# A change to a kernel

A Trainium2 kernel in raw Bass. Each change is traced through the code before it is run; then its result is given, and at the end why.

## The inputs

The reference program's inputs, by name, type and shape:

~~~text
x: float32 [1250, 1024]
src: int32 [20000]
dst: int32 [20000]
L0_gnn_ln_in_g: float32 [1024]
L0_gnn_ln_in_b: float32 [1024]
L0_gnn_W1: float32 [1024, 512]
L0_gnn_b1: float32 [512]
L0_gnn_W2: float32 [512, 256]
L0_gnn_b2: float32 [256]
L0_gnn_layer_Wa: float32 [3, 256, 256]
L0_gnn_layer_ba: float32 [3, 256]
L0_gnn_layer_Wb: float32 [3, 256, 256]
L0_gnn_layer_bb: float32 [3, 256]
L0_gnn_layer_ng: float32 [3, 256]
L0_gnn_layer_nb: float32 [3, 256]
L0_gnn_Wd1: float32 [256, 512]
L0_gnn_bd1: float32 [512]
L0_gnn_Wd2: float32 [512, 1024]
L0_gnn_bd2: float32 [1024]
L0_gnn_out_g: float32 [1024]
L0_gnn_out_b: float32 [1024]
L1_gnn_W_self0: float32 [1024, 1024]
L1_gnn_W_neigh0: float32 [1024, 1024]
L1_gnn_b0: float32 [1024]
L1_gnn_W_self1: float32 [1024, 1024]
L1_gnn_W_neigh1: float32 [1024, 1024]
L1_gnn_b1: float32 [1024]
~~~

## The kernel

This version passes the check below. Parts that the changes do not touch are left out, as marked.

~~~python
import concourse.bass as bass
from concourse import mybir
ALU = mybir.AluOpType
ACT = mybir.ActivationFunctionType
AX = mybir.AxisListType
F32 = mybir.dt.float32
F32R = mybir.dt.float32r
BF16 = mybir.dt.bfloat16
F16 = mybir.dt.float16
I32 = mybir.dt.int32
N, E = 1250, 20000
D, H, B, LAYERS = 1024, 512, 256, 3
NT = 125
T = N // NT
EC = 125
C = E // EC
PAIRS = T // 2
KD, KH, KB = D // 128, H // 128, B // 128
CH = 418
NCH = -(-N // CH)
NW = CH * NCH
EPS = 1e-5
HALVES = ((0, 0), (0, 1), (1, 0))
EXACT_COUNTS = 2 ** 12
EP = 80
DW = 50
WINDOWS = N // DW
KEYS = DW * T
GROUP = 2 * NT // DW
STATIC = 7
VISITS = STATIC + 1
# ... lines 32 to 34 left out
class Map:
    def __init__(self, nc, start):
        self.nc, self.at = nc, start
    def __call__(self, name, shape, dt):
        size = 2 if dt in (BF16, F16) else 4
        for n in shape[1:]:
            size *= n
        t = self.nc.alloc_sbuf_tensor_at(name, list(shape), dt, offset=self.at)
        self.at += -(-size // 32) * 32
        return t
def newton_rstd(dve, done, count, rstd, var_eps, root, scratch):
    dve.reciprocal(rstd, root).then_inc(done, 1)
    dve.wait_ge(done, count + 1)
    dve.tensor_tensor(scratch, rstd, rstd, ALU.mult).then_inc(done, 1)
    dve.wait_ge(done, count + 2)
    dve.tensor_tensor(scratch, scratch, var_eps, ALU.mult).then_inc(done, 1)
    dve.wait_ge(done, count + 3)
    dve.tensor_scalar(scratch, scratch, -0.5, 1.5, ALU.mult, ALU.add).then_inc(done, 1)
    dve.wait_ge(done, count + 4)
    dve.tensor_tensor(rstd, rstd, scratch, ALU.mult).then_inc(done, 1)
    dve.wait_ge(done, count + 5)
# ... lines 56 to 73 left out
def graph_block(nc, block, sem, io, s):
    RING, HT, NE = 12, T // 2, NT + 1
    dst_in, src_in, table_in, visit_in, consts_in = (sem("dst_in"), sem("src_in"), sem("table_in"),
        sem("visit_in"), sem("consts_in"))
    x_in = [sem("x_in0"), sem("x_in1")]
    w_in, w_hi, w_ready = [sem("gw_in0"), sem("gw_in1")], sem("gw_hi"), sem("gw_ready")
# ... lines 80 to 85 left out
    hot_ready, hot_free = sem("hot_ready"), sem("hot_free")
    more_visit, more_picked, more_picks, more_tab, more_ready, more_free = (sem("more_visit"), sem("more_picked"),
        sem("more_picks"), sem("more_tab"), sem("more_ready"), sem("more_free"))
    counts_out = sem("counts_out")
    stat_step, var_ready, root_ready, norm_step, norm_ready = (sem("stat_step"), sem("var_ready"), sem("root_ready"),
        sem("norm_step"), sem("norm_ready"))
    xhat_ready, xhat_read, xt_affine, xt_hi, xt_split = (sem("xhat_ready"), sem("xhat_read"), sem("xt_affine"),
        sem("xt_hi"), sem("xt_split"))
    z1_mm, z1_relu, z1_hi, z1_split = sem("z1_mm"), sem("z1_relu"), sem("z1_hi"), sem("z1_split")
    at_stored, eye_added = [sem("at_stored0"), sem("at_stored1")], sem("eye_added")
    padded, places_set = sem("padded"), sem("places_set")
    at = Map(nc, s.work_at)
# ... lines 98 to 100 left out
    hot_keys = at("hot_keys", [128, RING, KEYS], BF16)
    hot_src = at("hot_src", [128, RING, 128], BF16)
    z1_f32 = at("z1_f32", [128, KH, 2 * NE], F32)
    assert at.at <= s.ring_at, at.at - s.ring_at
    at = Map(nc, s.ring_at + 8192)
    more_keys = at("more_keys", [128, GROUP, KEYS], BF16)
    more_src = at("more_src", [128, GROUP, 128], BF16)
    offsets = at("offsets", [128, 2, WINDOWS, VISITS], F32)
    assert at.at <= s.stage_at
    at = Map(nc, s.stage_at)
# ... lines 111 to 113 left out
    tab = at("tab", [128, 2, WINDOWS, VISITS], F32)
# ... lines 115 to 121 left out
    var_eps, root, rstd, shift, scratch = [at(n, [128, 2], F32) for n in ("var_eps", "root", "rstd", "shift", "scratch")]
    trips_i = at("trips_i", [128, PAIRS], I32)
    iota = at("iota", [128, KEYS], F16)
    assert at.at <= nc.sbuf_usable_end, at.at - nc.sbuf_usable_end
    at = Map(nc, s.wide_at)
    w_f32 = [at(f"w_f32_{n}", [128, 1024], F32) for n in range(KD // 2 + 1)]
# ... lines 128 to 134 left out
    cols = at("range_cols", [128, 2], F32)
# ... lines 136 to 138 left out
    assert at.at <= s.wide_at + 8 * NW * KH
    ps_counts, ps_x, ps_z1 = s.banks[0:GROUP], s.banks[5:7], [s.banks[b] for b in (7, 5, 6, 7)]
    def node_cols(p, n=2):
        return slice(2 * p * NT, 2 * p * NT + n * NT)
    def rows_slot(p, u):
        return 1 if u else 2 * (p % 2)
    def tile_halves(p):
# ... lines 146 to 151 stand in the diff
        sp.dma_start(src_i[0:EP, :, :].rearrange("p j e -> p (j e)"), io["src_chunks"]).then_inc(src_in, 16)
        sp.dma_start(visit_ids[0:1, :, :].rearrange("p g v -> p (g v)"), io["visit_ids"]).then_inc(visit_in, 16)
        sp.dma_start(iota[:, :], io["iota"]).then_inc(visit_in, 16)
# ... lines 155 to 161 left out
        def load_rows(p):
            for u in range(2):
                sp.wait_ge(xhat_ready, 2 * p + u - 1)
                t = 2 * p + u
                sp.dma_start(x_rows[u][:, :], io["x"][t * NT:t * NT + 128, :]).then_inc(x_in[u], 16)
        load_rows(1)
        for p in range(PAIRS):
            if p + 2 < PAIRS:
                load_rows(p + 2)
            sp.wait_ge(counts_out, 2 * GROUP * (p + 1))
            if p >= 2:
# ... lines 173 to 178 stand in the diff
        def take_root(p):
            act.wait_ge(var_ready, p + 1)
            act.activation(root[0:NT, :], var_eps[0:NT, :], ACT.Sqrt).then_inc(root_ready, 1)
        def normalize(p, u):
            t = 2 * p + u
            act.wait_ge(norm_ready, p + 1)
            act.wait_ge(x_in[u], 16 * (p + 1))
            if p > 0:
                act.wait_ge(xhat_read, t - 1)
            act.activation(xhat[u][0:NT, :], x_rows[u][0:NT, :], ACT.Identity, bias=shift[0:NT, u:u + 1],
                           scale=rstd[0:NT, u:u + 1]).then_inc(xhat_ready, 1)
        def affine(p, u):
# ... lines 191 to 194 left out
            for k in range(KD):
                act.activation(xt_f32[:, k, :], ps_x[k // 4][:, (k % 4) * NT:(k % 4 + 1) * NT], ACT.Identity,
                               bias=s.ln_gb[:, 1, k:k + 1], scale=s.ln_gb[:, 0, k:k + 1]).then_inc(xt_affine, 1)
# ... lines 198 to 301 left out
    def _(dve):
# ... lines 303 to 306 left out
        def statistics(p):
# ... lines 308 to 314 left out
            dve.tensor_scalar(var_eps[0:NT, :], mean_var[0:NT, :, 1], EPS, None, ALU.add).then_inc(var_ready, 1)
        def normalizer(p):
            dve.wait_ge(var_ready, p + 1)
            dve.wait_ge(root_ready, p + 1)
            newton_rstd(dve, norm_step, 5 * p, rstd[0:NT, :], var_eps[0:NT, :], root[0:NT, :], scratch[0:NT, :])
# ... lines 320 to 330 stand in the diff
            with dve.Fori(first_trip, last_trip) as trip:
                dve.tensor_scalar(visits[0:EP, own], visits[0:EP, own], 1.0, None, ALU.add).then_inc(more_visit, 1)
                dve.wait_ge(more_visit, trip)
                dve.tensor_scalar(more_pick[0:EP, 0, :], visits[0:EP, own], chunk_ids[0:EP, 0:1], None, ALU.is_equal)
                dve.tensor_scalar(more_pick[0:EP, 1, :], visits[0:EP, own], chunk_ids[0:EP, 1:2], None, ALU.is_equal)\
# ... lines 336 to 432 left out
        for p in range(PAIRS):
            for j in range(GROUP):
# ... lines 435 to 443 left out
                if p == 0:
# ... lines 445 to 448 left out
                    if j == 3:
# ... lines 450 to 455 stand in the diff
            for j in range(GROUP):
                visit(n, GROUP * p + j, STATIC - 1)
                n += 1
            if p + 2 < PAIRS:
# ... lines 460 to 468 left out
    def _(pe):
        def turn_norm(p, u):
            t = 2 * p + u
            pe.wait_ge(xhat_ready, t + 1)
            if t > 0:
                pe.wait_ge(xt_affine, KD * t)
            if p + u > 1:
                pe.wait_ge(z1_relu, KH * (p + u - 1) - 1)
            for k in range(KD):
                mm = pe.transpose(ps_x[k // 4][:, (k % 4) * NT:(k % 4 + 1) * NT],
# ... lines 479 to 487 stand in the diff
            for q in range(2):
                for j in range(2):
                    mm = pe.matmul(out[0:EC, q * width:(q + 1) * width], keys[q][0:EP, j, :], chosen(j),
                                   start=(j == 0), stop=(j == 1))
            return mm
        def more(p, first_trip, last_trip):
            with pe.Fori(first_trip, last_trip) as trip:
# ... lines 495 to 499 left out
                for j in range(GROUP):
                    mm = pe.matmul(ps_counts[j][:, 0:KEYS], more_src[0:EC, j, :], more_keys[0:EC, j, :],
                                   start=False, stop=False)
                mm.then_inc(more_free, 1)
        def dense(p):
# ... lines 505 to 507 left out
            own = slice(p % 2, p % 2 + 2)
# ... lines 509 to 560 left out
def encoder_block(nc, block, sem, io, s):
    w_in, w_hi, w_ready, w_free = sem("w_in"), sem("w_hi"), sem("w_ready"), sem("w_free")
    wd_in = [sem(f"wd_in{k}") for k in range(3)]
    wd_hi, wd_ready = sem("wd_hi"), sem("wd_ready")
# ... lines 565 to 567 left out
    z_mm, z_out, z_hi, z_split = sem("z_mm"), sem("z_out"), sem("z_hi"), sem("z_split")
    g_mm, g_hi, g_lo = sem("g_mm"), sem("g_hi"), sem("g_lo")
    b_mm, b_added, b_step, b_root, b_norm = (sem("b_mm"), sem("b_added"), sem("b_step"), sem("b_root"),
        sem("b_norm"))
    b_stats, b_var = sem("b_stats"), sem("b_var")
    t_mm, t_out, h_added, h_hi, h_ready = sem("t_mm"), sem("t_out"), sem("h_added"), sem("h_hi"), sem("h_ready")
    x_copied, x_summed = sem("x_copied"), sem("x_summed")
    at = Map(nc, s.stage_at)
    w_f32 = at("w_f32", [128, 1024], F32)
# ... lines 577 to 583 left out
    deg_parts = nc.alloc_sbuf_tensor_at("deg_parts", [128, T, NT], F32, offset=at.at)
    degrees = nc.alloc_sbuf_tensor_at("degrees", [128, NT], F32, offset=at.at + 4 * T * 128)
    zb = at("zb", [128, T, B], F32)
    assert at.at <= nc.sbuf_usable_end, at.at - nc.sbuf_usable_end
    at = Map(nc, s.work_at)
    ht = at("ht", [128, 2, KB, NW], F32R)
    zt = at("zt", [128, 2, KB, NW], F32R)
    gn = at("gn", [128, 2, T, B], F32R)
# ... lines 592 to 597 stand in the diff
    UNITS = UNIT_B1 + LAYERS - 1
    SLOT = [0, 1, 0, 1, 0]
    FREED = [0, 0, 1, 2, 3]
    ZC = KB * NCH
    TILES = [0] + [min(T, (c + 1) * CH // NT) for c in range(NCH)]
    GROUPS = list(zip(TILES, TILES[1:]))
    ROOTS = len(GROUPS)
    assert GROUPS == [(0, 3), (3, 6), (6, 10)]
# ... lines 606 to 709 left out
        def roots(i, group):
            lo, hi = GROUPS[group]
            act.wait_ge(b_var, ROOTS * i + group + 1)
            act.activation(b_rt[0:NT, lo:hi], b_ve[0:NT, lo:hi], ACT.Sqrt).then_inc(b_root, 1)
# ... lines 714 to 797 left out
        def normalize(i, group):
            lo, hi = GROUPS[group]
            dve.wait_ge(b_var, ROOTS * i + group + 1)
            dve.wait_ge(b_root, ROOTS * i + group + 1)
            newton_rstd(dve, b_step, (T + 5 * ROOTS) * i + hi + 5 * group, b_rs[0:NT, lo:hi], b_ve[0:NT, lo:hi],
                        b_rt[0:NT, lo:hi], b_scr[0:NT, lo:hi])
            for t in range(lo, hi):
                dve.tensor_scalar(zb[0:NT, t, :], zb[0:NT, t, :], b_mv[0:NT, t, 0:1], b_rs[0:NT, t:t + 1],
                                  ALU.subtract, ALU.mult).then_inc(b_norm, 1)
# ... lines 807 to 871 left out
    def _(pe):
# ... lines 873 to 913 left out
        def turn(i, lo, hi):
            for t in range(lo, hi):
                pe.wait_ge(b_norm, T * i + t + 1)
                if t >= 2:
                    pe.wait_ge(t_out, KB * (T * i + t - 1))
                for k in range(KB):
                    mm = pe.transpose(ps_t[t % 2][:, k * NT:(k + 1) * NT], zb[0:NT, t, k * 128:(k + 1) * 128],
                                      s.ident[0:NT, 0:NT])
                mm.then_inc(t_mm, 1)
# ... lines 923 to 932 left out
        def layer(i, last):
# ... lines 934 to 947 left out
            if last:
                last_dense(0)
                turn(i, 6, T)
                for c in range(1, NCH):
# ... lines 952 to 954 left out
            turn(i, 6, T)
            next_g(i, 6, T)
# ... lines 957 to 965 stand in the diff
                       lambda h, k: s.wide[:, h, k, cols], KH)
            mm.then_inc(z_mm, 1)
        pe.wait_ge(z_mm, ZC)
        pe.sem_inc(w_free, 1)
        pe.wait_ge(deg_summed, 1)
        pe.transpose(ps_t[1][0:NT, 0:T], degrees[0:T, :], s.ident[0:T, 0:T]).then_inc(deg_turned, 1)
        pe.wait_ge(w_ready, UNIT_WA + 1)
# ... lines 973 to 985 left out
def decoder_block(nc, block, sem, io, s):
    x_in, y_in, row_in = s.dx_in, s.dy_in, s.row_in
    y_mm, y_added, z1_ready, z2_ready = sem("y_mm"), sem("y_added"), sem("z1_ready"), sem("z2_ready")
    mean_ready, sq_ready = [[sem(f"dec_{n}{j}") for j in range(2)] for n in ("mean_ready", "sq_ready")]
    root_ready, rstd_step = sem("dec_root_ready"), sem("dec_rstd_step")
    const_set, shift_ready, x2_ready = sem("const_set"), sem("shift_ready"), sem("x2_ready")
# ... lines 992 to 999 stand in the diff
    z_sum = [at(f"z_sum{u}", [128, 1], F32) for u in range(2)]
    minus_mean = [[at(f"dec_minus_mean{j}{u}", [128, 1], F32) for u in range(2)] for j in range(2)]
# ... lines 1002 to 1014 stand in the diff
            sp.wait_ge(z1_ready, t - 1)
            sp.wait_ge(sq_ready[0], t - 1)
            sp.dma_start(y[t % 2][:, :], io["x_bd"][t * NT:t * NT + 128, :]).then_inc(y_in[t % 2], 16)
        def load_x(t):
            if t >= 3:
                sp.wait_ge(z2_ready, t - 2)
            sp.dma_start(xo[t % 3][:, :], io["x_ob"][t * NT:t * NT + 128, :]).then_inc(x_in[t % 3], 16)
# ... lines 1022 to 1027 stand in the diff
            if t >= 3:
                store(t - 3)
        for layer in range(2):
            sp.dma_start(s.sage_bias[:, layer, :], io["sage_b"][layer:layer + 1, :].to_broadcast([128, D]))\
              .then_inc(s.bias_in, 16)
        for t in range(T - 3, T):
            store(t)
# ... lines 1035 to 1040 stand in the diff
            pool.memset(x2[u][:, :], 0.0).then_inc(const_set, 1)
        for u in range(2):
            pool.dma_start(w_f32[u][:, :], io["w_neigh"][0, 0, u]).then_inc(wn_in[u], 16)
        for k in range(KD):
            u = k % 2
            pool.wait_ge(z2_ready, k + 1)
            pool.wait_ge(wn_in[u], 16 * (k // 2) + 16)
            hi, lo = [s.w_neigh[:, h, k * 512:(k + 1) * 512] for h in range(2)]
            pool.tensor_copy(hi, w_f32[u][:, :]).then_inc(wn_hi, 1)
            pool.wait_ge(wn_hi, k + 1)
            pool.tensor_tensor(lo, w_f32[u][:, :], raw(hi), ALU.subtract).then_inc(wn_ready, 1)
# ... lines 1052 to 1173 stand in the diff
                          s.rows[u][0:NT, k * 128:(k + 1) * 128], s.ident[0:NT, 0:NT])
    mm.then_inc(s.turned, 1)
def sage_block(nc, block, sem, io, s):
    rows_in, bias_in, rows, b_rows = s.rows_in, s.bias_in, s.rows, s.sage_bias
    turned, ht_ready, st_hi, st_ready, h_used = (s.turned, sem("ht_ready"), sem("st_hi"),
        sem("st_ready"), sem("h_used"))
# ... lines 1180 to 1184 left out
    res_in = [sem("res_in0"), sem("res_in1")]
    w_in, w_hi, w_ready = [sem("sw_in0"), sem("sw_in1")], sem("sw_hi"), sem("sw_ready")
# ... lines 1187 to 1195 stand in the diff
    res = [at(f"res{u}", [128, 2, 512], F32) for u in range(2)]
    f_st = at("f_st", [128, 2, 6], F32)
# ... lines 1198 to 1205 stand in the diff
    def counted(phase):
        return T * phase, T * ((phase + 1) // 2), T * (phase // 2)
    @block.sync
    def _(sp):
        for landed, count in s.x2_landed:
            sp.wait_ge(landed, count)
        def load_rows(i, u):
            sp.wait_ge(o_out[u], 16 * (HF + 2) + 16 * i)
            sp.dma_start(rows[u][:, :], io["h1_dram"][bass.ds(2 * i + u, 1), :, :].rearrange("a p d -> (a p) d"))\
              .then_inc(rows_in[u], 16)
        def load_counts(phase, i, u):
# ... lines 1217 to 1222 left out
            if l == 1:
                if hf == 0:
                    sp.wait_ge(o_out[u], 16 * (T + 1) + 16 * i)
                else:
                    sp.wait_ge(o_out[u], 16 * (T + 1) + 16 * HF)
                    sp.wait_ge(f_normed, 2 * t + 2)
                sp.dma_start(res[u][:, 0, :], io["x2_dram"][bass.ds(t, 1), :, 512 * hf:512 * hf + 512]
                             .rearrange("a p d -> (a p) d")).then_inc(res_in[u], 16)
# ... lines 1231 to 1236 stand in the diff
                    for u in range(2):
                        sp.wait_ge(turned, 2 * i + u - 1)
                        load_rows(i, u)
            if agg:
                with sp.Fori(0, HF - 1) as i:
# ... lines 1242 to 1245 left out
                        load_rows(0, u)
                for u in range(2):
# ... lines 1248 to 1253 stand in the diff
            if phase == 0:
                continue
            w = io["w_self" if agg else "w_neigh"]
            to = s.w_self if agg else s.w_neigh
            for u in range(2):
                pool.dma_start(w_f32[u][:, :], w[l, hf, u]).then_inc(w_in[u], 16)
            if phase >= 2:
                pool.wait_ge(h_used, T * (phase - 1) + 2)
            for k in range(KD):
# ... lines 1263 to 1266 left out
                pool.tensor_copy(hi, w_f32[u][:, :]).then_inc(w_hi, 1)
                pool.wait_ge(w_hi, c + 1)
                pool.tensor_tensor(lo, w_f32[u][:, :], raw(hi), ALU.subtract).then_inc(w_ready, 1)
                pool.wait_ge(w_ready, c + 1)
# ... lines 1271 to 1280 stand in the diff
        for u in range(2):
            if phase + 1 < len(PHASES):
                stage(phase + 1, 0, u)
            tile(phase, HF - 1, u)
    @block.scalar
    def _(act):
        def stage(phase, i, u):
            n0, g0, o0 = counted(phase)
            t = 2 * i + u
            cols = bass.ds(t * NT, NT)
            if phase == 4:
                act.wait_ge(turned, t + 1)
                carry_waits(act, s.carried)
                for b in range(2):
                    act.activation(ht[:, 4 * b:4 * b + 4, cols],
                                   ps_t[b][:, 0:4 * NT].rearrange("p (k n) -> p k n", k=4), ACT.Copy)\
                       .then_inc(ht_ready, 1)
                act.wait_ge(ht_ready, 2 * t + 3)
            act.wait_ge(h_used, n0 + t + 1)
            carry_waits(act, s.carried)
            act.activation(st[u][:, 0, :, :], ht[:, :, cols], ACT.Copy).then_inc(st_hi, 1)
        def tile(phase, i, u):
            l, hf, agg = PHASES[phase]
            n0, g0, o0 = counted(phase)
            t = 2 * i + u
            whole = bass.ds(t, 1)
            if not agg:
                act.wait_ge(h_used, n0 + t + 3)
                carry_waits(act, s.carried)
                act.activation(g[0:NT, 0, bass.ds(t, 1), :].rearrange("p a n -> p (a n)"), ps_g[u][0:NT, :],
                               ACT.Copy).then_inc(g_hi, 1)
            elif l == 0:
                act.wait_ge(o_done, o0 + t + 3)
                act.activation(o[u][0:NT, :], o[u][0:NT, :], ACT.Relu).then_inc(o_relu, 1)
                act.wait_ge(o_relu, o0 + t + 1)
                act.dma_start(io["h1_dram"][whole, :, 512 * hf:512 * hf + 512].rearrange("a p d -> (a p) d"), o[u][:, :])\
                   .then_inc(o_out[u], 16)
            elif hf == 0:
                act.wait_ge(o_done, o0 + t + 3)
                act.dma_start(io["y_dram"][whole, :, :].rearrange("a p d -> (a p) d"), o[u][:, :]).then_inc(o_out[u], 16)
            else:
                act.wait_ge(f_var, t + 1)
                act.activation(f_rt[0:NT, :], f_ve[0:NT, :], ACT.Sqrt).then_inc(f_root, 1)
                act.wait_ge(f_norm, t + 1)
                for h, y in enumerate((res[u][0:NT, 1, :], o[u][0:NT, :])):
                    act.activation(rows[u][0:NT, 512 * h:512 * h + 512], y, ACT.Identity, bias=f_sh[u][0:NT, :],
                                   scale=f_rs[u][0:NT, :]).then_inc(f_normed, 1)
# ... lines 1328 to 1339 stand in the diff
    @block.vector
    def _(dve):
        def stage(phase, i, u):
            n0, g0, o0 = counted(phase)
            t = 2 * i + u
            dve.wait_ge(st_hi, n0 + t + 1)
            dve.tensor_tensor(st[u][:, 1, :, :], ht[:, :, bass.ds(t * NT, NT)], raw(st[u][:, 0, :, :]),
                              ALU.subtract).then_inc(st_ready, 1)
        def tile(phase, i, u):
# ... lines 1349 to 1367 left out
            dve.scalar_tensor_tensor(out=o[u][0:NT, :], in0=ps_a[u][0:NT, :], scalar=s.deg_inv[0:NT, bass.ds(t, 1)],
                                     in1=o[u][0:NT, :], op0=ALU.mult, op1=ALU.add).then_inc(o_done, 1)
            if l == 1 and hf == 1:
# ... lines 1371 to 1374 left out
                dve.wait_ge(f_root, t + 1)
                newton_rstd(dve, f_step, 8 * t + 3, f_rs[u][0:NT, :], f_ve[0:NT, :], f_rt[0:NT, :], f_sc[0:NT, :])
# ... lines 1377 to 1385 stand in the diff
        def turn(i, u):
            t = 2 * i + u
            pe.wait_ge(rows_in[u], 16 * i + 16)
            pe.wait_ge(ht_ready, 2 * t + 1)
            turn_rows(pe, s, u)
        def product(out, u, w):
            for k in range(KD):
                for p, (a, b) in enumerate(HALVES):
                    mm = pe.matmul(out, st[u][:, a, k, :], w[:, b, k * 512:(k + 1) * 512],
                                   start=(k == 0 and p == 0), stop=(k == KD - 1 and p == 2))
            return mm
        def tile(phase, i, u):
            l, hf, agg = PHASES[phase]
            n0, g0, o0 = counted(phase)
            t = 2 * i + u
            pe.wait_ge(st_ready, n0 + t + 1)
            if not agg:
                pe.wait_ge(g_lo, g0 + t + 1)
                product(ps_g[u][0:NT, :], u, s.w_neigh).then_inc(h_used, 1)
                return
            pe.wait_ge(o_done, o0 + t + 1)
            product(ps_self[u][0:NT, :], u, s.w_self).then_inc(h_used, 1)
            pe.wait_ge(g_lo, g0 + 2)
            pe.wait_ge(a_in[u], 16 * (HF * (o0 // T) + i) + 16)
            def products(cast):
                for k in range(T):
                    for h in range(2):
                        mm = pe.matmul(ps_a[u][0:NT, :], cast(a_st[u][0:NT, k, :]), cast(g[0:NT, h, k, :]),
                                       start=(k == 0 and h == 0), stop=(k == T - 1 and h == 1))
                mm.then_inc(o_mm, 1)
# ... lines 1416 to 1422 stand in the diff
                        turn(i + 1, u)
            for u in range(2):
# ... lines 1425 to 1432 stand in the diff
                pe.wait_ge(w_ready, KD * phase)
# ... lines 1434 to 1436 left out
def places(nc):
    s = Places()
    at = Map(nc, -(-nc.sbuf_base // 32) * 32)
    s.ident = at("ident", [128, 128], F32)
# ... lines 1441 to 1446 left out
    s.wide = at("wide", [128, 2, KH, NW], F32R)
    s.at_at = at.at
    s.at_ = at("a_turned", [128, T, NW], F32R)
    s.work_at = at.at
    at.at += 2 * KD * NW * 4
# ... lines 1452 to 1455 left out
    at = Map(nc, s.g_at + 2 * T * 512 * 4)
    s.w_self = at("w_self", [128, 2, KD * 512], F32R)
    s.w_neigh = at("w_neigh", [128, 2, KD * 512], F32R)
# ... lines 1459 to 1470 stand in the diff
    s.dy_in = [nc.alloc_semaphore(f"dy_in{u}") for u in range(2)]
    s.row_in = nc.alloc_semaphore("row_in")
    s.rows_in = [nc.alloc_semaphore(f"rows_in{u}") for u in range(2)]
    s.bias_in = nc.alloc_semaphore("bias_in")
    s.turned = nc.alloc_semaphore("turned")
    s.carried = nc.alloc_semaphore("carried")
    s.banks = [nc.alloc_psum_tensor(f"bank{b}", [128, 512], F32) for b in range(8)]
    return s
def layout(inputs):
# ... lines 1480 to 1482 left out
    def cols(v):
# ... lines 1484 to 1494 left out
    out = {
# ... lines 1496 to 1507 left out
        "w_units": np.concatenate([
# ... lines 1509 to 1511 left out
            + [pair(g["layer_Wb"][i], g["layer_Wa"][i + 1] if i + 1 < LAYERS else empty) for i in range(1, LAYERS)]),
# ... lines 1513 to 1517 left out
        "ln_gb": np.stack([cols(g["ln_in_g"]), cols(g["ln_in_b"])], 1),
    }
# ... lines 1520 to 1527 stand in the diff
    import numpy as np
# ... lines 1529 to 1531 left out
    io = {name: nc.dram_tensor(name, a.shape, mybir.dt.from_np(a.dtype), kind="ExternalInput").ap()
          for name, a in arrays.items()}
    for name, shape in (("at_dram", (T, 128, T, NT)), ("x2_dram", (T, 128, D)), ("h1_dram", (T, 128, D)),
                        ("x_bd", (N + 128 - NT, D)), ("x_ob", (N + 128 - NT, D)),
                        ("y_dram", (T, 128, 512))):
        io[name] = nc.dram_tensor(name, shape, F32, kind="Internal").ap()
    io["out"] = nc.dram_tensor("out", (N, D), F32, kind="ExternalOutput").ap()
# ... lines 1539 to 1541 left out
~~~

## The check

Each version is built for the chip and then run in the instruction-level simulator with its race detector on. The run must end, and the outputs must be finite and agree with the reference within bounds. A version can fail by a data race, a semaphore race, a deadlock, NaN or inf, wrong values, a read of memory that it has not written, or a refusal by the build. The simulator fills memory that was never written with NaN and refuses most reads of bytes that still belong to an earlier tile.

## Change 1, to the kernel above

~~~diff
--- before.py
+++ after.py
@@ -146,6 +146,13 @@
         return [(0, 2 * p), (1, 2 * p + 1)] if p % 2 == 0 else [(1, 2 * p), (0, 2 * p + 1)]
     def window_visits(p):
         return slice(p * GROUP, (p + 1) * GROUP)
+    def visit_place(p, i):
+        n = GROUP * STATIC * p + i
+        if p > 0 and i < GROUP:
+            return more_src, more_keys, i, n - GROUP + 1
+        in_ring = [m for m in range(n + 1) if m < GROUP * STATIC or m % (GROUP * STATIC) >= GROUP]
+        r = len(in_ring) - 1
+        return hot_src, hot_keys, r % RING, in_ring[r - RING] + 1 if r >= RING else 0
     @block.sync
     def _(sp):
         sp.dma_start(dst_i[0:EP, :, :].rearrange("p j e -> p (j e)"), io["dst_chunks"]).then_inc(dst_in, 16)
@@ -173,6 +180,9 @@
                 sp.wait_ge(eye_added, 2 * (p - 1))
             for t in (2 * p, 2 * p + 1):
                 sp.dma_start(io["at_dram"][t, :, :, :], raw(s.at_[:, :, t * NT:(t + 1) * NT])).then_inc(at_stored[p % 2], 16)
+        s.rows_normed, s.turns_read = (xhat_ready, 2 * PAIRS), (xhat_read, 2 * PAIRS)
+        s.counts_read, s.dense_read = (counts_out, 2 * GROUP * PAIRS), (z1_relu, KH * PAIRS)
+        s.z1_filled, s.wide_padded, s.w2_split = z1_split, (padded, 3), (w_ready, KD // 2 + 1)
         s.at_landed = [(at_stored[u], 32 * ((PAIRS + 1 - u) // 2)) for u in range(2)]
     @block.scalar
     def _(act):
@@ -320,11 +330,11 @@
             dve.scalar_tensor_tensor(out=shift[0:NT, :], in0=mean_var[0:NT, :, 0], scalar=-1.0, in1=rstd[0:NT, :],
                                      op0=ALU.mult, op1=ALU.mult).then_inc(norm_ready, 1)
         def visit(n, g, v):
-            slot = n % RING
-            if n >= RING:
-                dve.wait_ge(hot_free, n - RING + 1)
-            dve.tensor_scalar(hot_src[0:EC, slot, 0:NT], iota[0:EC, 0:NT], tab[0:EC, 1, g, v:v + 1], None, ALU.is_equal)
-            dve.tensor_scalar(hot_keys[0:EC, slot, :], iota[0:EC, :], tab[0:EC, 0, g, v:v + 1], None, ALU.is_equal)\
+            place_src, place_keys, slot, freed = visit_place(n // (GROUP * STATIC), n % (GROUP * STATIC))
+            if freed:
+                dve.wait_ge(hot_free, freed)
+            dve.tensor_scalar(place_src[0:EC, slot, 0:NT], iota[0:EC, 0:NT], tab[0:EC, 1, g, v:v + 1], None, ALU.is_equal)
+            dve.tensor_scalar(place_keys[0:EC, slot, :], iota[0:EC, :], tab[0:EC, 0, g, v:v + 1], None, ALU.is_equal)\
                .then_inc(hot_ready, 1)
         def more(p, first_trip, last_trip):
             own = window_visits(p)
@@ -450,6 +460,8 @@
                         normalizer(1)
             if p == 0:
                 dve.wait_ge(trips_known, PAIRS + 1)
+            if p > 0:
+                dve.wait_ge(hot_free, GROUP * STATIC * p + GROUP)
             last_trip = dve.value_load(trips_i[0:1, p:p + 1], min_val=p + 2, max_val=(C - STATIC) * (p + 1) + 1)
             more(p, first_trip, last_trip)
             first_trip = last_trip
@@ -479,9 +491,9 @@
                                   xhat[u][0:NT, k * 128:(k + 1) * 128], s.ident[0:NT, 0:NT])
             mm.then_inc(xhat_read, 1)
         def count(n, j, start, stop):
-            slot = n % RING
+            place_src, place_keys, slot, _ = visit_place(n // (GROUP * STATIC), n % (GROUP * STATIC))
             pe.wait_ge(hot_ready, n + 1)
-            mm = pe.matmul(ps_counts[j][:, 0:KEYS], hot_src[0:EC, slot, :], hot_keys[0:EC, slot, :],
+            mm = pe.matmul(ps_counts[j][:, 0:KEYS], place_src[0:EC, slot, :], place_keys[0:EC, slot, :],
                            start=start, stop=stop)
             mm.then_inc(hot_free, 1)
         def choose(out, width, chosen):
@@ -592,6 +604,10 @@
     h_f32 = at("h_f32", [128, KB, NW], F32)
     wd_f32 = [at(f"wd_f32_{u}", [128, D], F32) for u in range(2)] + [w_f32]
     assert at.at <= s.ring_at, at.at - s.ring_at
+    s.h_split, s.z1_products, s.z1_split = (h_ready, T * LAYERS), (z_mm, KB * NCH * (LAYERS + 1) + KH * NCH), z_split
+    s.z1_relued = (z_out, KB * NCH * (LAYERS + 1) + KH * NCH)
+    s.wd_split, s.z1_chunks = wd_ready, 2 + KB * NCH * (LAYERS + 1)
+    s.rows_turned, s.sums_free = (t_out, KB * T * LAYERS), (b_norm, T * LAYERS)
     ps_z, ps_g, ps_t = s.banks[0:2], s.banks[2:6], s.banks[6:8]
     B2, BA, NG, NB, BD = KH, KH + KB, KH + KB + KB * LAYERS, KH + KB + 2 * KB * LAYERS, KH + KB + 3 * KB * LAYERS
     UNIT_W2, UNIT_WA, UNIT_B0, UNIT_WD1, UNIT_B1 = range(5)
@@ -957,9 +973,14 @@
             pe.wait_ge(g_mm, T * i + 2 * T)
             pe.sem_inc(w_free, 1)
         w2 = s.wring[:, 0, :, :].rearrange("p h (k m) -> p h k m", k=KH)
-        pe.wait_ge(w_ready, UNIT_W2 + 1)
+        pe.wait_ge(*s.w2_split)
+        pe.wait_ge(*s.counts_read)
         for j in range(ZC):
             m, cols = chunk(j)
+            if m == 0:
+                pe.wait_ge(s.z1_filled, min(PAIRS, -(-cols.stop // (2 * NT))))
+            if cols.stop > N:
+                pe.wait_ge(*s.wide_padded)
             if j >= 2:
                 pe.wait_ge(z_out, j - 1)
             mm = dense(ps_z[j % 2][:, 0:CH], lambda h, k: w2[:, h, k, m * 128:(m + 1) * 128],
@@ -992,8 +1013,8 @@
     x2_turned, ht_filled = sem("x2_turned"), sem("ht_filled")
     x2_out = [sem("x2_out0"), sem("x2_out1")]
     wn_in, wn_hi, wn_ready = [sem("wn_in0"), sem("wn_in1")], sem("wn_hi"), sem("wn_ready")
-    at = Map(nc, s.dec_at)
-    w_f32 = [at(f"wn_f32_{u}", [128, 512], F32) for u in range(2)]
+    at = Map(nc, s.dec_small_at)
+    w_f32 = s.wn_f32
     squares = at("squares", [128, D], BF16)
     eps = at("eps", [128, 1], F32)
     y_sum = [at(f"y_sum{u}", [128, 2], F32) for u in range(2)]
@@ -1002,13 +1023,11 @@
     shift = [at(f"dec_shift{u}", [128, 1], F32) for u in range(2)]
     square_sum, var_eps, root, rstd, scratch = [[at(f"dec_{n}{u}", [128, 2], F32) for u in range(2)]
         for n in ("square_sum", "var_eps", "root", "rstd", "scratch")]
-    assert at.at <= s.row_at, at.at - s.row_at
-    at = Map(nc, s.row_at + 5 * 4 * D)
-    xo = s.xo + [at("dec_x2", [128, D], F32)]
-    y, z = s.xy, [at(f"dec_z{u}", [128, D], F32) for u in range(2)]
-    assert at.at <= s.ht_at, at.at - s.ht_at
+    assert at.at <= s.dec_small_at + 3456, at.at - s.dec_small_at
+    xo, y, z = s.xo, s.xy, s.dec_z
     gain_row = s.gain_row
     x2, banks, ht = s.rows, s.banks, s.ht
+    y_banks = [banks[2:4], banks[0:2]]
     @block.sync
     def _(sp):
         def load_y(t):
@@ -1022,6 +1041,7 @@
         def store(t):
             sp.wait_ge(x2_ready, t + 3)
             sp.dma_start(io["x2_dram"][t, :, :], x2[t % 2][:, :]).then_inc(x2_out[t % 2], 16)
+        sp.wait_ge(*s.h_split)
         for t in range(2, T):
             load_x(t)
             load_y(t)
@@ -1035,6 +1055,7 @@
         s.x2_landed = [(x2_out[u], 16 * (T // 2 + 1)) for u in range(2)]
     @block.gpsimd
     def _(pool):
+        pool.wait_ge(*s.z1_products)
         pool.memset(eps[:, :], EPS).then_inc(const_set, 1)
         pool.memset(square_sum[0][:, :], 1.0).then_inc(const_set, 1)
         for u in range(2):
@@ -1052,122 +1073,129 @@
             if k + 2 < KD:
                 pool.wait_ge(wn_ready, k + 1)
                 pool.dma_start(w_f32[u][:, :], io["w_neigh"][0, 0, k + 2]).then_inc(wn_in[u], 16)
+    def deviations(act, t, j):
+        u, own = t % 2, (t + j) % 2
+        act.wait_ge(mean_ready[j], t + 1)
+        act.wait_ge(sq_ready[1 - j], t + j)
+        act.activation(squares[0:NT, :], (z if j else y)[u][0:NT, :], ACT.Square,
+                       bias=minus_mean[j][u][0:NT, :], accum_out=square_sum[own][0:NT, j:j + 1])\
+           .then_inc(sq_ready[j], 1)
+    def roots(act, t):
+        act.wait_ge(sq_ready[0], min(t + 1, T))
+        act.wait_ge(sq_ready[1], t)
+        act.activation(root[t % 2][0:NT, :], square_sum[t % 2][0:NT, :], ACT.Sqrt, bias=eps[0:NT, :],
+                       scale=1.0 / D).then_inc(root_ready, 1)
+    def normalize(act, t):
+        u = t % 2
+        act.wait_ge(shift_ready, t + 1)
+        act.wait_ge(x2_out[u], 16 * (t // 2) + 16)
+        act.wait_ge(x2_turned, t + 1)
+        act.activation(x2[u][0:NT, :], z[u][0:NT, :], ACT.Identity, bias=shift[u][0:NT, :],
+                       scale=rstd[(t + 1) % 2][0:NT, 1:2]).then_inc(x2_ready, 1)
+    def fill(act, t):
+        act.wait_ge(x2_turned, t + 3)
+        for b in range(2):
+            act.activation(ht[:, 4 * b:4 * b + 4, t * NT:(t + 1) * NT],
+                           banks[4 + 2 * (t % 2) + b][:, 0:4 * NT].rearrange("p (k n) -> p k n", k=4), ACT.Copy)\
+               .then_inc(ht_filled, 1)
+    s.wn_split, s.x1_read = (wn_ready, KD), (z2_ready, T - 2)
+    s.deviations, s.roots, s.normalize, s.fill = deviations, roots, normalize, fill
+    s.ht_filled, s.x2_done, s.y_products, s.y_read = ht_filled, (x2_ready, T + 2), (y_mm, T), y_added
     @block.scalar
     def _(act):
-        def deviations(t, j):
-            u, own = t % 2, (t + j) % 2
-            act.wait_ge(mean_ready[j], t + 1)
-            act.wait_ge(sq_ready[1 - j], t + j)
-            act.activation(squares[0:NT, :], (z if j else y)[u][0:NT, :], ACT.Square,
-                           bias=minus_mean[j][u][0:NT, :], accum_out=square_sum[own][0:NT, j:j + 1])\
-               .then_inc(sq_ready[j], 1)
-        def roots(t):
-            act.wait_ge(sq_ready[0], min(t + 1, T))
-            act.wait_ge(sq_ready[1], t)
-            act.activation(root[t % 2][0:NT, :], square_sum[t % 2][0:NT, :], ACT.Sqrt, bias=eps[0:NT, :],
-                           scale=1.0 / D).then_inc(root_ready, 1)
-        def normalize(t):
-            u = t % 2
-            act.wait_ge(shift_ready, t + 1)
-            act.wait_ge(x2_out[u], 16 * (t // 2) + 16)
-            act.wait_ge(x2_turned, t + 1)
-            act.activation(x2[u][0:NT, :], z[u][0:NT, :], ACT.Identity, bias=shift[u][0:NT, :],
-                           scale=rstd[(t + 1) % 2][0:NT, 1:2]).then_inc(x2_ready, 1)
-        def fill(t):
-            act.wait_ge(x2_turned, t + 3)
-            for b in range(2):
-                act.activation(ht[:, 4 * b:4 * b + 4, t * NT:(t + 1) * NT],
-                               banks[4 + 2 * (t % 2) + b][:, 0:4 * NT].rearrange("p (k n) -> p k n", k=4), ACT.Copy)\
-                   .then_inc(ht_filled, 1)
         for u in range(2):
             act.sem_inc(x2_out[u], 16)
         act.sem_inc(x2_turned, 2)
         act.wait_ge(const_set, 4)
-        for t in range(T):
+        for t in range(T - 1):
             if t >= 2:
-                fill(t - 2)
-            deviations(t, 0)
-            roots(t)
+                fill(act, t - 2)
+            deviations(act, t, 0)
+            roots(act, t)
             if t >= 1:
-                normalize(t - 1)
-            deviations(t, 1)
-        roots(T)
-        fill(T - 2)
-        normalize(T - 1)
-        fill(T - 1)
+                normalize(act, t - 1)
+            deviations(act, t, 1)
+        fill(act, T - 3)
+    def rstds(dve, t):
+        u = t % 2
+        ve, rs, sc = var_eps[u][0:NT, :], rstd[u][0:NT, :], scratch[u][0:NT, :]
+        dve.wait_ge(sq_ready[0], min(t + 1, T))
+        dve.wait_ge(sq_ready[1], t)
+        dve.tensor_scalar(ve, square_sum[u][0:NT, :], 1.0 / D, EPS, ALU.mult, ALU.add).then_inc(rstd_step, 1)
+        dve.wait_ge(root_ready, t + 1)
+        newton_rstd(dve, rstd_step, 6 * t + 1, rs, ve, root[u][0:NT, :], sc)
+    def second_shift(dve, t):
+        u = t % 2
+        dve.tensor_tensor(shift[u][0:NT, :], minus_mean[1][u][0:NT, :], rstd[(t + 1) % 2][0:NT, 1:2], ALU.mult)\
+           .then_inc(shift_ready, 1)
+    def tile(dve, t):
+        u = t % 2
+        dve.wait_ge(y_mm, t + 1)
+        dve.wait_ge(y_in[u], 16 * (t // 2) + 16)
+        for c in range(2):
+            cols = slice(512 * c, 512 * c + 512)
+            dve.scalar_tensor_tensor(out=y[u][0:NT, cols], in0=y_banks[u][c][0:NT, :], scalar=1.0,
+                                     in1=y[u][0:NT, cols], op0=ALU.mult, op1=ALU.add,
+                                     accum_out=y_sum[u][0:NT, c:c + 1]).then_inc(y_added, 1)
+        dve.wait_ge(y_added, 2 * t + 2)
+        dve.tensor_scalar(minus_mean[0][u][0:NT, :], y_sum[u][0:NT, 0:1], y_sum[u][0:NT, 1:2], -1.0 / D,
+                          ALU.add, ALU.mult).then_inc(mean_ready[0], 1)
+        dve.wait_ge(mean_ready[0], t + 1)
+        dve.wait_ge(x2_ready, t + 1)
+        dve.scalar_tensor_tensor(out=z[u][0:NT, :], in0=y[u][0:NT, :], scalar=minus_mean[0][u][0:NT, :],
+                                 in1=gain_row[0:NT, :], op0=ALU.add, op1=ALU.mult).then_inc(z1_ready, 1)
+        rstds(dve, t)
+        if t >= 1:
+            second_shift(dve, t - 1)
+        dve.wait_ge(z1_ready, t + 1)
+        dve.wait_ge(x_in[t % 3], 16 * (t // 3) + 16)
+        dve.scalar_tensor_tensor(out=z[u][0:NT, :], in0=z[u][0:NT, :], scalar=rstd[u][0:NT, 0:1],
+                                 in1=xo[t % 3][0:NT, :], op0=ALU.mult, op1=ALU.add,
+                                 accum_out=z_sum[u][0:NT, :]).then_inc(z2_ready, 1)
+        dve.wait_ge(z2_ready, t + 1)
+        dve.tensor_scalar(minus_mean[1][u][0:NT, :], z_sum[u][0:NT, :], -1.0 / D, None, ALU.mult)\
+           .then_inc(mean_ready[1], 1)
+    def last_rows(dve):
+        tile(dve, T - 1)
+        rstds(dve, T)
+        second_shift(dve, T - 1)
+    s.last_rows = last_rows
     @block.vector
     def _(dve):
-        def rstds(t):
-            u = t % 2
-            ve, rs, sc = var_eps[u][0:NT, :], rstd[u][0:NT, :], scratch[u][0:NT, :]
-            dve.wait_ge(sq_ready[0], min(t + 1, T))
-            dve.wait_ge(sq_ready[1], t)
-            dve.tensor_scalar(ve, square_sum[u][0:NT, :], 1.0 / D, EPS, ALU.mult, ALU.add).then_inc(rstd_step, 1)
-            dve.wait_ge(root_ready, t + 1)
-            newton_rstd(dve, rstd_step, 6 * t + 1, rs, ve, root[u][0:NT, :], sc)
-        def second_shift(t):
-            u = t % 2
-            dve.tensor_tensor(shift[u][0:NT, :], minus_mean[1][u][0:NT, :], rstd[(t + 1) % 2][0:NT, 1:2], ALU.mult)\
-               .then_inc(shift_ready, 1)
-        def tile(t):
-            u = t % 2
-            dve.wait_ge(y_mm, t + 1)
-            dve.wait_ge(y_in[u], 16 * (t // 2) + 16)
-            for c in range(2):
-                cols = slice(512 * c, 512 * c + 512)
-                dve.scalar_tensor_tensor(out=y[u][0:NT, cols], in0=banks[2 * u + c][0:NT, :], scalar=1.0,
-                                         in1=y[u][0:NT, cols], op0=ALU.mult, op1=ALU.add,
-                                         accum_out=y_sum[u][0:NT, c:c + 1]).then_inc(y_added, 1)
-            dve.wait_ge(y_added, 2 * t + 2)
-            dve.tensor_scalar(minus_mean[0][u][0:NT, :], y_sum[u][0:NT, 0:1], y_sum[u][0:NT, 1:2], -1.0 / D,
-                              ALU.add, ALU.mult).then_inc(mean_ready[0], 1)
-            dve.wait_ge(mean_ready[0], t + 1)
-            dve.wait_ge(x2_ready, t + 1)
-            dve.scalar_tensor_tensor(out=z[u][0:NT, :], in0=y[u][0:NT, :], scalar=minus_mean[0][u][0:NT, :],
-                                     in1=gain_row[0:NT, :], op0=ALU.add, op1=ALU.mult).then_inc(z1_ready, 1)
-            rstds(t)
-            if t >= 1:
-                second_shift(t - 1)
-            dve.wait_ge(z1_ready, t + 1)
-            dve.wait_ge(x_in[t % 3], 16 * (t // 3) + 16)
-            dve.scalar_tensor_tensor(out=z[u][0:NT, :], in0=z[u][0:NT, :], scalar=rstd[u][0:NT, 0:1],
-                                     in1=xo[t % 3][0:NT, :], op0=ALU.mult, op1=ALU.add,
-                                     accum_out=z_sum[u][0:NT, :]).then_inc(z2_ready, 1)
-            dve.wait_ge(z2_ready, t + 1)
-            dve.tensor_scalar(minus_mean[1][u][0:NT, :], z_sum[u][0:NT, :], -1.0 / D, None, ALU.mult)\
-               .then_inc(mean_ready[1], 1)
         dve.sem_inc(x2_ready, 2)
         dve.wait_ge(row_in, 16)
-        for t in range(T):
-            tile(t)
-        rstds(T)
-        second_shift(T - 1)
+        for t in range(T - 1):
+            tile(dve, t)
+    def turn(pe, t):
+        pe.wait_ge(x2_ready, t + 3)
+        if t >= 2:
+            pe.wait_ge(ht_filled, 2 * (t - 1))
+        for k in range(KD):
+            mm = pe.transpose(banks[4 + 2 * (t % 2) + k // 4][:, (k % 4) * NT:(k % 4 + 1) * NT],
+                              x2[t % 2][0:NT, k * 128:(k + 1) * 128], s.ident[0:NT, 0:NT])
+        mm.then_inc(x2_turned, 1)
+    s.turn_x2 = turn
     @block.tensor
     def _(pe):
         def product(t):
             if t >= 2:
                 pe.wait_ge(y_added, 2 * (t - 1))
+            pe.wait_ge(s.z1_split, s.z1_chunks + KH * (((t + 1) * NT - 1) // CH + 1))
+            if t == 1:
+                pe.wait_ge(*s.z1_relued)
             for c in range(2):
                 for k in range(KH):
+                    if t == c == 0:
+                        pe.wait_ge(s.wd_split, k + 1)
                     for p, (a, b) in enumerate(HALVES):
-                        mm = pe.matmul(banks[2 * (t % 2) + c][0:NT, :], s.wide[:, a, k, t * NT:(t + 1) * NT],
+                        mm = pe.matmul(y_banks[t % 2][c][0:NT, :], s.wide[:, a, k, t * NT:(t + 1) * NT],
                                        s.w_self[:, b, k * D + 512 * c:k * D + 512 * c + 512],
                                        start=(k == 0 and p == 0), stop=(k == KH - 1 and p == 2))
             mm.then_inc(y_mm, 1)
-        def turn(t):
-            pe.wait_ge(x2_ready, t + 3)
-            if t >= 2:
-                pe.wait_ge(ht_filled, 2 * (t - 1))
-            for k in range(KD):
-                mm = pe.transpose(banks[4 + 2 * (t % 2) + k // 4][:, (k % 4) * NT:(k % 4 + 1) * NT],
-                                  x2[t % 2][0:NT, k * 128:(k + 1) * 128], s.ident[0:NT, 0:NT])
-            mm.then_inc(x2_turned, 1)
         for t in range(T):
             product(t)
             if t >= 2:
-                turn(t - 2)
-        for t in range(T - 2, T):
-            turn(t)
+                turn(pe, t - 2)
 def turn_rows(pe, s, u):
     for k in range(KD):
         mm = pe.transpose(s.banks[4 + k // 4][:, (k % 4) * NT:(k % 4 + 1) * NT],
@@ -1187,9 +1215,9 @@
     o_set = sem("o_set")
     f_step, f_var, f_root, f_norm, f_normed = sem("f_step"), sem("f_var"), sem("f_root"), sem("f_norm"), sem("f_normed")
     g = nc.alloc_sbuf_tensor_at("g_rows", [128, 2, T, 512], F32R, offset=s.g_at)
-    at = Map(nc, s.dec_at)
     ht = s.ht
-    st = [at(f"h_stage{u}", [128, 2, KD, NT], F32R) for u in range(2)]
+    st = [nc.alloc_sbuf_tensor_at(f"h_stage{u}", [128, 2, KD, NT], F32R, offset=s.st_at[u]) for u in range(2)]
+    at = Map(nc, s.dec_small_at)
     a_st = [at(f"a_stage{u}", [128, T, NT], F32R) for u in range(2)]
     w_f32 = [at(f"w_stage{u}", [128, 512], F32) for u in range(2)]
     o = [at(f"o{u}", [128, 512], F32) for u in range(2)]
@@ -1198,8 +1226,8 @@
     f_mv = at("f_mv", [128, 2], F32)
     f_ve, f_rt, f_sc = [at(f"f_{n}", [128, 1], F32) for n in ("ve", "rt", "sc")]
     f_rs, f_sh = [[at(f"f_{n}{u}", [128, 1], F32) for u in range(2)] for n in ("rs", "sh")]
-    assert at.at <= s.ht_at, at.at - s.ht_at
-    ps_g, ps_self, ps_t, ps_a = s.banks[0:2], s.banks[2:4], s.banks[4:6], s.banks[6:8]
+    assert at.at <= s.st_at[1], at.at - s.st_at[1]
+    ps_g, ps_self, ps_t, ps_a = s.banks[2:4], s.banks[0:2], s.banks[4:6], s.banks[6:8]
     HF = T // 2
     OUT_ROWS = ((0, 120), (120, NT))
     PHASES = [(l, hf, agg) for l in range(2) for hf in range(2) for agg in range(2)]
@@ -1231,6 +1259,7 @@
                 if hf == 1:
                     sp.dma_start(res[u][:, 1, :], io["y_dram"][bass.ds(t, 1), :, :].rearrange("a p d -> (a p) d"))\
                       .then_inc(res_in[u], 16)
+        sp.wait_ge(*s.x2_done)
         for phase, (l, hf, agg) in enumerate(PHASES):
             if phase == 4:
                 with sp.Fori(1, HF) as i:
@@ -1248,6 +1277,7 @@
                     load_counts(phase, HF - 1, u)
     @block.gpsimd
     def _(pool):
+        pool.wait_ge(*s.x2_done)
         for u in range(2):
             pool.memset(o[u][:, :], 0.0).then_inc(o_set, 1)
         for phase, (l, hf, agg) in enumerate(PHASES):
@@ -1271,10 +1301,7 @@
                 if k + 2 < KD:
                     pool.dma_start(w_f32[u][:, :], w[l, hf, k + 2]).then_inc(w_in[u], 16)
     def through(eng, phase, stage, tile):
-        if phase == 0:
-            for u in range(2):
-                stage(phase, 0, u)
-        with eng.Fori(0, HF - 1) as i:
+        with eng.Fori(1 if phase == 0 else 0, HF - 1) as i:
             for u in range(2):
                 stage(phase, i + 1, u)
                 tile(phase, i, u)
@@ -1328,12 +1355,32 @@
                 act.wait_ge(f_normed, 2 * t + 6)
                 for p0, p1 in OUT_ROWS:
                     act.dma_start(io["out"][bass.ds(t * NT + p0, p1 - p0), :], rows[u][p0:p1, :]).then_inc(o_out[u], 16)
-        act.wait_ge(bias_in, 32)
         for u in range(2):
             act.sem_inc(o_out[u], 16)
         act.sem_inc(ht_ready, 1)
         act.sem_inc(f_normed, 4)
+        act.sem_inc(h_used, 2)
+        act.wait_ge(s.ht_filled, 4)
+        act.wait_ge(*s.wn_split)
+        act.wait_ge(*s.x1_read)
+        for u in range(2):
+            stage(0, 0, u)
+        s.deviations(act, T - 1, 0)
+        s.roots(act, T - 1)
+        s.normalize(act, T - 2)
+        s.deviations(act, T - 1, 1)
+        s.roots(act, T)
+        s.fill(act, T - 2)
+        stage(0, 1, 0)
+        tile(0, 0, 0)
+        s.normalize(act, T - 1)
+        stage(0, 1, 1)
+        s.fill(act, T - 1)
+        tile(0, 0, 1)
+        act.wait_ge(s.ht_filled, 2 * T)
         for phase in range(len(PHASES)):
+            if phase == 1:
+                act.wait_ge(bias_in, 32)
             through(act, phase, stage, tile)
         for u in range(2):
             act.wait_ge(o_out[u], 16 * (5 * HF + 1))
@@ -1377,9 +1424,16 @@
                 norm_shift(dve, f_sh[u][0:NT, :], f_mv[0:NT, :], f_rs[u][0:NT, :], f_norm)
         dve.sem_inc(g_lo, 2)
         dve.sem_inc(o_done, 2)
-        dve.wait_ge(bias_in, 32)
-        dve.wait_ge(o_set, 2)
+        for u in range(2):
+            stage(0, 0, u)
+        s.last_rows(dve)
+        for u in range(2):
+            stage(0, 1, u)
+            tile(0, 0, u)
         for phase in range(len(PHASES)):
+            if phase == 1:
+                dve.wait_ge(bias_in, 32)
+                dve.wait_ge(o_set, 2)
             through(dve, phase, stage, tile)
     @block.tensor
     def _(pe):
@@ -1416,7 +1470,7 @@
             exact_counts(pe, max_degree, products)
         def products(phase):
             first_of_layer, last_of_layer = phase == 4, phase == 3
-            with pe.Fori(0, HF - 1) as i:
+            with pe.Fori(1 if phase == 0 else 0, HF - 1) as i:
                 for u in range(2):
                     tile(phase, i, u)
                     if first_of_layer:
@@ -1425,8 +1479,11 @@
                 tile(phase, HF - 1, u)
                 if last_of_layer:
                     turn(0, u)
-        pe.sem_inc(h_used, 2)
         pe.sem_inc(o_mm, 2)
+        pe.wait_ge(s.y_read, 2 * (T - 1))
+        for u in range(2):
+            tile(0, 0, u)
+            s.turn_x2(pe, T - 2 + u)
         max_degree = pe.value_load(s.max_degree[0:1, 0:1], min_val=0, max_val=E)
         for phase in range(len(PHASES)):
             if phase > 0:
@@ -1459,12 +1516,17 @@
     s.rows = [at(f"h_rows{u}", [128, D], F32) for u in range(2)]
     s.sage_bias = at("sage_bias", [128, 2, D], F32)
     s.dec_at = at.at
-    s.row_at = s.work_at + 4 * KB * NW * 4
-    at = Map(nc, s.row_at)
+    s.wn_f32 = [at(f"wn_f32_{u}", [128, 512], F32) for u in range(2)]
+    dec_x1 = at("dec_x1", [128, D], F32)
+    s.dec_small_at = at.at
+    at.at += 3456
     s.gain_row = at("gain_row", [128, D], F32)
     s.xy = [at(f"dec_y{u}", [128, D], F32) for u in range(2)]
-    s.xo = [at(f"dec_x{u}", [128, D], F32) for u in range(2)]
-    s.ht_at = at.at + 3 * 4 * D + 8192
+    s.xo = [at("dec_x0", [128, D], F32), dec_x1, at("dec_x2", [128, D], F32)]
+    s.dec_z = [at(f"dec_z{u}", [128, D], F32) for u in range(2)]
+    s.st_at = [s.dec_at, at.at]
+    s.ht_at = at.at + 2 * KD * NT * 4
+    assert s.dec_small_at - s.dec_at >= 2 * KD * NT * 4
     s.ht = nc.alloc_sbuf_tensor_at("h_turned", [128, KD, N], F32, offset=s.ht_at)
     assert s.ht_at + 4 * KD * N <= nc.sbuf_usable_end
     s.dx_in = [nc.alloc_semaphore(f"dx_in{u}") for u in range(3)]
@@ -1520,8 +1582,8 @@
     return {name: np.ascontiguousarray(v) for name, v in out.items()}
 def program(nc, io):
     s = places(nc)
-    for stage in (graph_block, encoder_block, decoder_block, sage_block):
-        with nc.Block() as block:
+    with nc.Block() as block:
+        for stage in (graph_block, encoder_block, decoder_block, sage_block):
             stage(nc, block, nc.alloc_semaphore, io, s)
 def kernel(**inputs):
     import concourse.bacc as bacc
~~~

### Trace

1. The diff, hunk by hunk.
- `visit_place` moves the first GROUP=5 visits of each p>0 from the hot ring to `more_src`/`more_keys`.
- Graph SP publishes semaphores, all but `z1_filled` paired with a count: `rows_normed`, `turns_read`, `counts_read`, `dense_read`, `z1_filled`, `wide_padded`, `w2_split`.
- `visit`, `count` and a new `hot_free` wait before `more` use the new places.
- The encoder publishes `h_split`, `z1_products`, `z1_relued`, `rows_turned`, `sums_free` and others. Encoder PE gets waits before the chunk products.
- The decoder moves `w_f32`, the small tiles, `xo`, `z` and the y banks. Its last tile moves into the sage block.
- Sage moves `st`, swaps `ps_g` and `ps_self`, and peels phase 0.
- `places` gets a new layout.
- `program` opens one Block for all four stages, so the ends of the first three Blocks vanish.

2. Visit places. GROUP*STATIC is 35.
- For p=1, i=0: n=35, freed=31. That slot's last reader is the STATIC-1 visit n=30, which follows `more(0)` in the group.
- For i=4: n=39, freed=35, whose reader is n=34.
- For n=40, `in_ring` has 36 entries, r=35, slot 11. `in_ring[23]`=23, so freed=24. The previous user of slot 11 was r=23. The ring count is right.
- The last p=4 has n=140..174, and its first five wait for 136..140.
- `dve.wait_ge(hot_free, GROUP * STATIC * p + GROUP)` gives 40 for p=1, so the five borrowed slots are read before `more` writes them. PE needs from DVE only work already issued to reach 40. No cycle here.

3. PSUM from graph to encoder. `ps_counts` is banks 0..4 and encoder `ps_z` is banks 0..1. `pe.wait_ge(*s.counts_read)` asks for 2*5*5=50 before the first chunk. `z1_filled` asks for min(5, ceil(418/250))=2, then 4, then 5. The wide padding is awaited when `cols.stop` is 1254>1250. Bank 7, used by the degrees transpose, follows z1's split, which follows its read.

4. Decoder banks. Even tiles use banks 2..3, odd tiles 0..1. Product 0 avoids `ps_z`, and product 1 waits `z1_relued`. The last y tile, t=9, is odd and uses banks 0..1. Sage `ps_g` is banks 2..3, and `pe.wait_ge(s.y_read, 2 * (T - 1))`=18 covers tiles 0..8, so bank 2 is free when `tile(0, 0, 0)` writes it. Phase 1 uses banks 0..1 later, after all of `last_rows` on DVE. Closed.

5. Does the peel deadlock?
- ACT leaves the decoder after t=8 and then runs `fill(act, T - 3)`, that is fill(7), needing `x2_turned` 10 = 2 + turns 0..7. PE's loop ends with turn(7), which needs `x2_ready` 10 = 2 + normalize 0..7. Both exist.
- `stage(0, 0, u)` needs `h_used` 1 and 2, supplied by `act.sem_inc(h_used, 2)`.
- DVE stages twice and then runs tile 9: `y_mm` 10, then z2 with `x_in[0]` at 64 (loads 0, 3, 6, 9).
- `roots(9)` needs `sq_ready` 10 and 9. `normalize(8)` needs `shift_ready` 9, given inside tile 9.
- PE tile(0,0,0) gives `h_used` 3. turn 8 needs `x2_ready` 11 and `ht_filled` 14. fill(8) needs `x2_turned` 11.
- Stage(0,1,0) needs `h_used` 3. normalize(9) gives `x2_ready` 12 for turn 9. fill(9) needs `x2_turned` 12. The chain ends.

6. `st[0]` over `wn_f32` and `dec_x1`. The size is 8*125*4*2=8000 against 4096+4096=8192. `xo[1]` serves t=1, 4, 7. `x1_read` is `z2_ready` 8, which is tile 7, and `wn_split` is 8. Both are awaited before stage(0,0,0). The borrowed bytes are free.

7. Sage's small tiles start at `dec_small_at`, over gain, y and x. SP and Pool wait `x2_done`=12, which is normalize(9), the last reader of z and shift. That closes too.

8. The early decoder loads. Decoder SP loops over `range(2, T)`, so the t=0 and t=1 loads and `gain_row` are issued earlier, through `s.dx_in`, `s.dy_in`, `s.row_in` and the shared tiles `s.xy`, `s.xo`, `s.gain_row`. The diff does not touch that code and its guard is left out. Where did `s.xo[1]` lie before, and where does it lie now?
- The old `row_at` was `work_at + 4*KB*NW*4` = work_at+40128. That is exactly past encoder `ht` and `zt` (20064 each), at the start of `gn` (20480 bytes). Gain, two y and two x made 5*4096=20480, filling `gn` exactly. So the old early loads needed only `gn` to be dead.
- The new `dec_x1` lies 4096 bytes past `dec_at`, ahead of `dec_small_at`, and so before `gain_row`.

9. Is that inside `zt`? The old `ht_at` is work_at+40128+20480+20480=work_at+81088. With `g_at` at `wide_at`, an inference since the line is left out, `work_at` is g_at+40128+50176=g_at+90304. `dec_at` is g_at+40960+65536+16384=g_at+122880. `dec_x1` then spans g_at+126976..131072. `zt` spans g_at+110368..130432. The new `ht_at` comes to g_at+171200, close to the old g_at+171392, which supports the inference. So 3456 bytes of `dec_x1` cover the tail of `zt`.

10. Who orders that load against `zt`? `zt` appears to hold the split aggregate that the last encoder layer reads after `gn` is done. A guard written for `gn` alone would let the DMA write `zt` while it is filled or read. `sp.wait_ge(*s.h_split)` stands in decoder SP, after the early loads, and protects only t≥2. No printed line renews the guard of the t=1 load.

11. The lost Block boundary from graph to encoder. Encoder `w_f32`, `deg_parts` and `zb` lie from `stage_at` on and overlay graph tiles there. The diff adds waits only on encoder PE. The pairs `rows_normed`, `turns_read`, `dense_read`, `rows_turned` and `sums_free` are assigned, but no printed wait takes them. Unchanged code could not use attributes that did not exist before. Graph SP's last waits visible in the loop are `counts_out` 50 and `eye_added` 6 at p=4. The first covers the visit tables; whether it also covers ACT's last read of `x_rows` and PE's last read of `xhat` depends on lines left out. Beyond these waits, an encoder SP DMA into those bytes has no printed cross-engine order. Issue order on SP does not supply one.

12. Weighing. Counts, banks, the peel and the sage overlays close. Two places stay open, both unordered writes: the early `dec_x1` load over `zt`, and encoder prefetches over graph staging once the Block ends are gone, with hand-over pairs that are set but not awaited. Both would show as data races, the encoder one first. The guards are partly in left-out lines, so a pass remains possible. The forecast is a data race.

Verdict before the run: it fails with a data race (chance of passing: 42 in 100).

### Result

The version passed the check.

## Why change 1 passed

A near version failed with a data race:

~~~text
RaceCondition: Single-core race (core 0)
WRITE(h_stage0_6261) without proper synchronization with prior op READ(wn_f32_0_63) which is Pool instruction #143, but this WRITE is only synchronized with Pool instructions through #121.
Prior Instruction I-5504 :  PL TensorTensor wait:S[wn_hi]>=7 out=[dt.float32r@w_neigh_59_set+7168:[[8192, 128], [1, 512]]] in=[dt.float32@wn_f32_0_63_set:[[512, 128], [1, 512]], dt.float32@w_neigh_59_set+3072:[[8192, 128], [1, 512]]] op=AluOpType.subtract  update:S[wn_ready]++1
[cut]
~~~

From that version to this one:

~~~diff
--- before.py
+++ after.py
@@ -1099,4 +1099,5 @@
                            banks[4 + 2 * (t % 2) + b][:, 0:4 * NT].rearrange("p (k n) -> p k n", k=4), ACT.Copy)\
                .then_inc(ht_filled, 1)
+    s.wn_split, s.x1_read = (wn_ready, KD), (z2_ready, T - 2)
     s.deviations, s.roots, s.normalize, s.fill = deviations, roots, normalize, fill
     s.ht_filled, s.x2_done, s.y_products, s.y_read = ht_filled, (x2_ready, T + 2), (y_mm, T), y_added
@@ -1361,4 +1362,6 @@
         act.sem_inc(h_used, 2)
         act.wait_ge(s.ht_filled, 4)
+        act.wait_ge(*s.wn_split)
+        act.wait_ge(*s.x1_read)
         for u in range(2):
             stage(0, 0, u)
~~~

The easiest place to break is `st[0]`. `s.st_at = [s.dec_at, at.at]` puts its 2\*8\*125\*4 = 8000 bytes over both `wn_f32` tiles (2048 each) and `dec_x1` (4096). With one Block, ACT reaches `stage(0, 0, u)` while Pool may still be splitting `w_neigh`.

The near version lacked `act.wait_ge(*s.wn_split)`. Its message names the write to `h_stage0` against Pool's subtract reading `wn_f32_0`. `wn_hi>=7` and offset 3072 make that k = 6. The checker found ACT ordered with Pool only through #121, not #143. `h_used` came from ACT's own `sem_inc`, and `ht_filled` is ACT's own count, so neither says that Pool has finished.

Here `wn_split` is `(wn_ready, KD)`. Each subtract adds one, so 8 needs all eight, and they are the last readers of these tiles. The rule comes from the message and the code: a byte reused by another engine, with no barrier or Block end between, needs a wait that covers its last reader.

`x1_read` asks for `z2_ready` 8, tiles 0 to 7, covering `xo[1]` at t = 1, 4, 7. ACT already had that order: `deviations(act, 8, 1)` waits `mean_ready[1]` 9, which DVE issues after `z2_ready` 9. Dropping `x1_read` alone was not run.

On a chip. No chip run of this version is shown, and a pass in the simulator leaves that open.

The trace in hindsight. Step 6 checked the decisive overlap and closed it correctly. The forecast failed in steps 10 to 12. Step 10's "No printed line renews the guard of the t=1 load" and step 11's "no printed wait takes them" turned an order that was not seen into a missing one. Step 11 also needs the addresses of `x_rows` and `xhat`, which it never had, and unused hand-over pairs do not make a race. The printed PE wait on `s.z1_filled` reaches 5 pairs and orders PE's reads of `s.wide`; by itself it does not order an SP DMA, so it does not settle step 11's concern.

Step 9's arithmetic recounts correctly (3456 bytes), but it rests on an inferred `g_at`. An overlap in address is not yet a race. The run reported neither fault, so the passing version shows no sign of them; which line orders each one is not shown.

Step 6 could have added that the z2 part was already implied through `mean_ready[1]`. The counts in steps 2 to 5 recount correctly. Step 2 names the wrong reader, though: visits n = 30 to 34 lie in the hot ring, and the last readers of the `more_src` and `more_keys` slots before n = 35 are the matmuls of `more(0)`. PE issues those before the matmul of n = 30, and matmuls complete in program order, so the waits for 31 to 35 still cover them.

To carry over. When stages are merged into one Block and a tile is laid over another stage's buffers, find the last reader of each overlaid buffer on every engine and the wait that counts it. Do not rank an overlap as a race while its addresses or its order are only inferred.
